# A change to a kernel

A Trainium2 kernel in raw Bass. Each change is traced through the code before it is run; then its result is given, and at the end why.

## The inputs

The reference program's inputs, by name, type and shape:

~~~text
x: float32 [32, 256, 256]
ctx_2048: float32 [32, 77, 512]
g_xattn: float32 [1]
g_ffn: float32 [1]
L0_xattn_w_qkv: float32 [768, 256]
L0_xattn_w_proj: float32 [256, 256]
L0_xattn_b_proj: float32 [256]
L0_ffn_router_gate: float32 [256, 8]
L0_ffn_gate_w: float32 [8, 256, 1024]
L0_ffn_up_w: float32 [8, 256, 1024]
L0_ffn_down_w: float32 [8, 1024, 256]
~~~

## The kernel

This version passes the check below. Parts that the changes do not touch are left out, as marked.

~~~python
import concourse.bass as bass
from concourse import mybir
from contextlib import ExitStack
F32, F16, BF16, I32, U16 = mybir.dt.float32, mybir.dt.float16, mybir.dt.bfloat16, mybir.dt.int32, mybir.dt.uint16
ALU = mybir.AluOpType
ACT = mybir.ActivationFunctionType
AX = mybir.AxisListType.X
B, N, C, NC = 32, 256, 256, 77
H, D = 16, 16
NK = NC + N
T = B * N
E, I, K = 8, 1024, 2
CAP = int(1.25 * ((T * K + E - 1) // E))
TS = 256
REGION = T + TS
NT = T * K // TS + E - 1
ROW = C + 4
WPIECE = 6 * 512
WS = 64.0
EPS = 1e-5
USES = [(3, "post", 0), (4, "post", 1), (5, "pre", 0), (6, "post", 2), (7, "post", 3), (8, "pre", 1),
        (9, "post", 4), (10, "pre", 2), (11, "pre", 3)]
PRE = sum(u[1] == "pre" for u in USES)
W_SLOTS = (1, 12, 13)
def uses_of(body):
    return [u for u in USES if (body >= 1 if u[1] == "post" else body < B - 1)]
def use(body, kind, k):
    if isinstance(body, int):
        before = sum(len(uses_of(b)) for b in range(-1, body))
        return before + [u[1:] for u in uses_of(body)].index((kind, k))
    return (body - 1) * len(USES) + len(uses_of(-1)) + len(uses_of(0)) + [u[1:] for u in USES].index((kind, k))
class At:
    def __init__(self, n, half, par):
        self.n, self.half, self.par = n, half, par
    def next(self):
        return At(self.n + 1, self.half + self.par, 1 - self.par)
    def prev(self):
        return At(self.n - 1, self.half - (1 - self.par), 1 - self.par)
def at(n):
    return At(n, n // 2, n % 2)
def settle(eng, waits_over):
    eng.sem_inc(waits_over, 1)
def wait(eng, sem, value):
    if isinstance(value, int) and value <= 0:
        return
    eng.wait_ge(sem, value)
def flamingo_block(nc, x, ctx_kT, ctx, g_xattn, g_ffn, wqkvT, wprojT, b_proj, router_w, gate_w, up_w, down_w, out):
    slots = nc.dram_tensor("slots", [E * REGION + TS, ROW], F32).ap()
    wsplit = nc.dram_tensor("wsplit", [E, 4, 128, WPIECE], F16).ap()
    q_turn = nc.dram_tensor("q_turn", [2, 8, D, 2, 2, 2 * N], F16).ap()
    k_turn = nc.dram_tensor("k_turn", [2, 8, D, 2, 2, 2 * NK], F16).ap()
    ctx_stack = ExitStack()
    with ctx_stack:
        def sb(name, shape, dt=F32):
            return ctx_stack.enter_context(nc.sbuf_tensor(name, shape, dt))
        def sem(name):
            return ctx_stack.enter_context(nc.semaphore(name))
        bank = [ctx_stack.enter_context(nc.psum_tensor(f"pair{i}", [128, 2, 512], F32)) for i in range(2)]
        ptx_ps = ctx_stack.enter_context(nc.psum_tensor("ptx_ps", [128, 512], F32))
        ptc_ps = ctx_stack.enter_context(nc.psum_tensor("ptc_ps", [128, 512], F32))
        o_ps = ctx_stack.enter_context(nc.psum_tensor("o_ps", [128, 512], F32))
        misc = ctx_stack.enter_context(nc.psum_tensor("misc", [128, 512], F32))
# ... lines 63 to 70 left out
        before = sb("before", [128, 8, 8])
# ... lines 72 to 94 left out
        ve2 = sb("ve2", [128, 2])
        rs1 = sb("rs1", [128, 2])
        rs2 = sb("rs2", [128, 2])
        xn = sb("xn", [128, 2, 256])
        xTh = sb("xTh", [128, 2, 256], F16)
        xTl = sb("xTl", [128, 2, 256], F16)
        qs = sb("qs", [128, 2, 2, N], F16)
        ks = sb("ks", [128, 2, 2, NK], F16)
        qst = sb("qst", [128, 2, 4, 2, N], F16)
        kst = sb("kst", [128, 2, 4, 2, NK], F16)
        vh = sb("vh", [128, 2, 3, H, D + 1], F16)
        vl = sb("vl", [128, 2, 3, H, D], F16)
        negmax = sb("negmax", [128, 2, 2])
        p = sb("p", [128, 2, 2, NK])
        p_high = p[:].bitcast(BF16)[:, :, :, 1:2 * NK:2]
        pl = sb("pl", [128, 2, 2, NK], F16)
        ptx = sb("ptx", [128, 2, 2, 2, 2, 128], U16)
        ptc = sb("ptc", [NC, 2, 2, 2, 128], U16)
        ident_b = sb("ident_b", [128, 128], BF16)
        ident_h = sb("ident_h", [128, 128], F16)
        rden = sb("rden", [128, 16])
        o = sb("o", [128, 2, 256])
        oTh = sb("oTh", [128, 2, 256], F16)
        oTl = sb("oTl", [128, 2, 256], F16)
        row = sb("row", [128, 2, 2, ROW])
        xn2T = sb("xn2T", [128, 2, 256])
        lmax = sb("lmax", [128, 2])
        lg = sb("lg", [128, 2, 8])
        ex = sb("ex", [128, 2, 8])
        esum = sb("esum", [128, 2])
        pr = sb("pr", [128, 2, 8])
        gt = sb("gt", [128, 2, 8, 8])
        eq = sb("eq", [128, 2, 8, 8])
        rank = sb("rank", [128, 2, 8])
        oh = sb("oh", [128, 2, 2, 8])
        ohp = sb("ohp", [128, 2, 2, 8])
        pg = sb("pg", [128, 2, 2])
        den = sb("den", [128, 2])
        gsel = sb("gsel", [128, 2, 2])
        sel = sb("sel", [128, 2, 8], F16)
        seen = sb("seen", [128, 8], F16)
# ... lines 136 to 197 left out
        s_dve = sem("dve_order")
# ... lines 199 to 216 left out
        turned, ptx_out, ptc_out = sem("probs_turned"), sem("ptx_out"), sem("ptc_out")
        pv_done, o_out = sem("pv_done"), sem("o_out")
        xn2t_ready, lg_ready, ex_ready, sel_ready, idx_ready = (
            sem("xn2t_ready"), sem("logits_ready"), sem("router_exp"), sem("sel_ready"), sem("idx_ready"))
# ... lines 221 to 232 left out
        def pre_use(b, k):
            return use(b.n - 1, "pre", k)
        def post_use(b, k):
            return use(b.n + 1, "post", k)
        def head_at(b, h, lag, heads, post, pre):
            n = h - lag
            if n < 0:
                return (b.prev(), n + H) if post else None
            if n >= H:
                return (b.next(), n - H) if pre else None
            return (b, n) if heads else None
        class Chain:
            def __init__(self, eng, s, after=None):
                self.eng, self.s, self.base, self.n, self.after = eng, s, 0, 0, after
            def __call__(self, ins):
                self.n += 1
                ins.then_inc(self.s, 1)
                self.eng.wait_ge(self.s, self.base + self.n)
                if self.after:
                    settle(self.eng, self.after)
            def rest(self):
                self.base, self.n = self.base + self.n, 0
        def batches(eng, body, chain=None):
            def part(*a):
                if chain:
                    chain.rest()
                body(*a)
            part(at(-1), False, False, True)
            part(at(0), True, False, True)
            part(at(1), True, True, True)
            part(at(2), True, True, True)
            if chain:
                chain.rest()
                start = chain.base
            with eng.Fori(1, (B - 2) // 2) as i:
                for j in (1, 2):
                    if chain:
                        chain.n = 0
                        chain.base = start + (i - 1) * (2 * chain.per) + (j - 1) * chain.per
                    body(At(2 * i + j, i + j // 2, j % 2), True, True, True)
                    if chain:
                        assert chain.n == chain.per, (chain.n, chain.per)
            if chain:
                chain.base, chain.n = start + (B - 4) * chain.per, 0
            part(at(B - 1), True, True, False)
            part(at(B), False, True, False)
        def tiles(eng, body, chain=None):
            def part(*a):
                if chain:
                    chain.rest()
                body(*a)
# ... lines 284 to 290 left out
            with eng.Fori(1, (NT - 1) // 2) as i:
                for j in (1, 2):
                    if chain:
                        chain.n = 0
                        chain.base = start + (i - 1) * (2 * chain.per) + (j - 1) * chain.per
                    body(At(2 * i + j, i + j // 2, j % 2))
                    if chain:
                        assert chain.n == chain.per, (chain.n, chain.per)
            if chain:
                chain.base, chain.n = start + (NT - 3) * chain.per, 0
            part(at(NT))
        block = ctx_stack.enter_context(nc.Block())
        @block.sync
        def _(sp):
            def load_batch(b):
                par = b.par
                wait(sp, xn_ready, b.n - 1)
                sp.dma_start(xb[:, par], x[bass.ds(b.n, 1)].rearrange("a (t p) c -> p (a t) c", p=128)).then_inc(s_x[par], 16)
                wait(sp, ctx_split, 2 * (b.n - 1))
                sp.dma_start(ckraw[:, par], ctx_kT[bass.ds(b.n, 1)].rearrange("a p c k -> p (a c) k")).then_inc(s_ck[par], 16)
                sp.dma_start(cvraw[:, par], ctx[bass.ds(b.n, 1), :, C:].rearrange("a k c -> k (a c)")).then_inc(s_cv[par], 16)
            def load_weights(b, e, q):
                wait(sp, w_split, 3 * (b.n - 1))
                for k, w in enumerate((gate_w, up_w)):
                    sp.dma_start(wst[:, b.par, k].rearrange("p (k c) -> p k c", k=2),
                                 w[bass.ds(e, 1), :, bass.ds(q * 256, 256)].rearrange("a (k p) c -> p (a k) c", p=128)
                                 ).then_inc(s_w[b.par], 16)
                sp.dma_start(wst[:, b.par, 2].rearrange("p (k c) -> p k c", k=2),
                             down_w[bass.ds(e, 1), bass.ds(q * 256, 256), :].rearrange("a (k p) c -> p (a k) c", p=128)
                             ).then_inc(s_w[b.par], 16)
            def stack(b):
                for step, turn_, made, stacks, saved, stacked in ((1, q_turn, qs, qst, q_saved, q_stacked),
# ... lines 323 to 327 left out
                    for s in (0, 1):
                        copies = turn_[b.par].rearrange("h d i j n -> (h d) i j n")
                        copies = copies[:, :, s] if step == 1 else copies[:, s]
                        sp.dma_start(copies, made[:, s].rearrange("p c n -> p (c n)").unsqueeze(1).to_broadcast(
                            [128, 2, 2 * (N if step == 1 else NK)])).then_inc(saved, 16)
                    wait(sp, pv_done, 16 * (b.n - 1))
                    settle(sp, sp_waits_over)
                    sp.wait_ge(saved, 32 * (b.n + 1))
                    sp.dma_start(stacks[:, b.par].rearrange("p a c n -> p a (c n)"),
                                 turn_[b.par].rearrange("(a h) d i j n -> (h d i j) a n", h=2)).then_inc(stacked[b.par], 16)
            def store_weights(b, e, q):
                sp.wait_ge(w_split, 3 * (b.n + 1))
                sp.dma_start(wsplit[bass.ds(e, 1), bass.ds(q, 1)].rearrange("a q p c -> p (a q c)"),
                             wout[:, b.par].rearrange("p s c -> p (s c)")).then_inc(s_wst[b.par], 16)
            def load_residual(b):
                wait(sp, s_xst[b.par], 16 * b.half)
                wait(sp, row_ready, b.n - 1)
                sp.dma_start(xr[:, b.par], x[bass.ds(b.n, 1)].rearrange("a (t p) c -> p (a t) c", p=128)).then_inc(s_xr[b.par], 16)
            def store_x1(b):
                sp.wait_ge(x1_ready, b.n + 1)
                sp.dma_start(out[bass.ds(b.n * N, N)].rearrange("(t p) c -> p t c", p=128), xr[:, b.par]).then_inc(s_xst[b.par], 16)
# ... lines 349 to 364 left out
            def step(b, q0, q2):
                load_batch(b.next().next())
                store_x1(b.prev())
                load_residual(b.next())
                stack(b.next())
                store_weights(b, *q0)
                load_weights(b.next().next(), *q2)
# ... lines 372 to 391 left out
            def load_tile(t):
                e = nc.values_load(tabs[0:1, 0, bass.ds(t.n, 1)], engines=(mybir.EngineType.SP,), min_val=0, max_val=E - 1,
                                   skip_runtime_bounds_check_because="the table is clipped")
                r0 = nc.values_load(tabs[0:1, 1, bass.ds(t.n, 1)], engines=(mybir.EngineType.SP,), min_val=0, max_val=E * REGION,
                                    skip_runtime_bounds_check_because="the table is clipped")
                new = nc.values_load(tabs[0:1, 2, bass.ds(t.n, 1)], engines=(mybir.EngineType.SP,), min_val=0, max_val=1,
                                     skip_runtime_bounds_check_because="it is a comparison's result")
                wait(sp, gf_ready, t.n - 1)
                sp.dma_start(xe[:, t.par], slots[bass.ds(r0, TS)].rearrange("(s p) c -> p s c", p=128)).then_inc(s_xe[t.par], 16)
                wait(sp, y_filled, t.n - 1)
                sp.dma_start(wb[:, t.par], wsplit[bass.ds(e, 1)].rearrange("a q p c -> p (a q) c"),
                             cond=new).then_inc(s_wl[t.par], 16)
# ... lines 404 to 413 left out
        def _(pool):
# ... lines 415 to 437 left out
            def body(b, heads, post, pre):
                nb, lb = b.next(), b.prev()
                for h in range(H):
                    if heads:
                        g = b.n * H + h
                        pool.wait_ge(expd, g + 1)
                        wait(pool, turned, g - 1)
                        pool.tensor_tensor(pl[:, h % 2], p[:, h % 2], p_high[:, h % 2], ALU.subtract).then_inc(plow, 1)
                    if pre and h == 0:
                        pool.wait_ge(ve1_ready, nb.n + 1)
                        pool.tensor_tensor(rs1[:], ve1[:], mhalf[:], ALU.pow).then_inc(rs1_ready, 1)
                    if pre and h in (2, 3):
                        if h == 2:
                            wait(pool, k_saved, 32 * nb.n)
                        else:
                            wait(pool, pv_done, 16 * (nb.n - 1))
                        src, high, low_, loaded, made = (
                            (ckraw[:, nb.par], ks[:, 0, :, 0:NC], ks[:, 1, :, 0:NC], s_ck, s_kh) if h == 2 else
                            (cvraw[:, nb.par].rearrange("p (h d) -> p h d", h=H), vh[0:NC, nb.par, 0, :, 0:D],
                             vl[0:NC, nb.par, 0], s_cv, s_vh))
                        pool.wait_ge(loaded[nb.par], 16 * (nb.half + 1))
                        settle(pool, pool_waits_over)
                        pool.tensor_copy(high, src).then_inc(made, 1)
                        pool.wait_ge(made, nb.n + 1)
                        pool.tensor_tensor(low_, src, high, ALU.subtract).then_inc(ctx_split, 1)
                    if post and h == 4:
                        pool.wait_ge(ve2_ready, lb.n + 1)
                        pool.tensor_tensor(rs2[:], ve2[:], mhalf[:], ALU.pow).then_inc(rs2_ready, 1)
                    if post and 11 <= h < 15:
                        c, t = (h - 11) // 2, (h - 11) % 2
                        pool.wait_ge(idx_ready, lb.n + 1)
                        settle(pool, pool_waits_over)
                        pool.indirect_dma_start(out=slots[:], out_offset=bass.IndirectOffsetOnAxis(ap=idx[:, lb.par, c, t:t + 1], axis=0),
                                                in_=row[:, lb.par, t], in_offset=None).then_inc(s_scat[lb.par], 16)
            batches(pool, body)
            pool.wait_ge(s_padi, 2)
            for e in range(E):
                for s in (0, 1):
                    pool.indirect_dma_start(out=slots[:], out_offset=bass.IndirectOffsetOnAxis(ap=padi[:, s, e:e + 1], axis=0),
                                            in_=padrow[:, s], in_offset=None).then_inc(s_pads, 16)
            pool.wait_ge(s_dummy, 32)
            for par in (0, 1):
                pool.wait_ge(s_xst[par], 16 * B // 2)
            def add_tile(t):
                pool.wait_ge(y_out, t.n + 1)
                wait(pool, s_add, 32 * t.n)
                settle(pool, pool_waits_over)
                for s in (0, 1):
                    pool.indirect_dma_start(out=out[:], out_offset=bass.IndirectOffsetOnAxis(ap=toki[:, t.par, s:s + 1], axis=0),
                                            in_=y[:, t.par, s], in_offset=None, compute_op=ALU.add).then_inc(s_add, 16)
# ... lines 488 to 493 left out
        def _(act):
# ... lines 495 to 497 left out
            def ctx_out(b, h):
                g = b.n * H + h
                act.wait_ge(turned, g + 1)
                wait(act, pv_done, g - 1)
                act.copy(ptc[:, h % 2].rearrange("p s t q -> p (s t q)"), ptc_ps[0:NC].bitcast(U16)[:, 0:512]).then_inc(ptc_out, 1)
            def body(b, heads, post, pre):
                nb, lb = b.next(), b.prev()
                for h in range(H):
                    if bh := head_at(b, h, 2, heads, post, pre):
                        ctx_out(*bh)
                    if heads:
                        g = b.n * H + h
                        act.wait_ge(maxed, g + 1)
                        wait(act, turned, g - 1)
                        for t in (0, 1):
                            last = act.activation(p[:, h % 2, t], bank[h % 2][:, t, 0:NK], ACT.Exp,
                                                  bias=negmax[:, h % 2, t:t + 1])
                        last.then_inc(expd, 1)
                    for slot, kind, k in USES:
                        if slot != h or not (post if kind == "post" else pre):
                            continue
                        if kind == "post" and k in (0, 2):
                            act.wait_ge(filled, post_use(lb, k) + 1)
                        if kind == "post" and k == 0:
                            act.copy(oTh[:].rearrange("p k t -> p (k t)"), misc[:]).then_inc(ot_hi, 1)
                        if kind == "post" and k == 2:
                            act.copy(xn2T[:].rearrange("p k t -> p (k t)"), misc[:]).then_inc(emptied, 1)
                        if kind == "post" and k == 3:
                            act.wait_ge(lg_ready, lb.n + 1)
                            act.activation(ex[:], lg[:], ACT.Exp).then_inc(ex_ready, 1)
                        if kind == "pre":
                            act.wait_ge(filled, pre_use(nb, k) + 1)
                            if k == 1:
                                wait(act, q_saved, 32 * nb.n)
                            if k == 2:
                                wait(act, k_saved, 32 * nb.n)
                            dst, src = (
                                (xTh[:].rearrange("p k t -> p (k t)"), misc[:]) if k == 0 else
                                (qs[:, 0].rearrange("p c t -> p (c t)"), misc[:]) if k == 1 else
                                (ks[:, 0, :, NC:NK], misc[:].rearrange("p (c t) -> p c t", c=2)) if k == 2 else
                                (vh[:, nb.par, 1:3, :, 0:D], misc[:].rearrange("p (t h d) -> p t h d", t=2, h=H)))
                            act.copy(dst, src).then_inc(pre_hi, 1)
                    if heads and h in W_SLOTS:
                        n = W_SLOTS.index(h)
                        if n == 0:
                            act.wait_ge(s_w[b.par], 48 * (b.half + 1))
                            wait(act, s_wst[b.par], 16 * b.half)
                        act.mul(wout[:, b.par, n], wst[:, b.par, n], WS).then_inc(w_high, 1)
            batches(act, body)
            def turned_high(t):
                act.wait_ge(et_filled, t.n + 1)
                act.copy(eTh[:, t.par].rearrange("p k t -> p (k t)"), misc[:]).then_inc(et_hi, 1)
            def high(t, c):
                u = t.n * 8 + c
                act.wait_ge(mult_done, u + 1)
                act.copy(hh[:, c % 4], h32[:, c % 2]).then_inc(hhi_done, 1)
# ... lines 554 to 572 left out
        def _(pe):
            def mm(out_, l, r, start, stop, **kw):
                return pe.matmul(out_, l, r, start=start, stop=stop, **kw)
            def three(dst, lh, ll, rh, rl):
                for n, (l, r) in enumerate(((lh, rh), (ll, rh), (lh, rl))):
                    for k in (0, 1):
                        last = mm(dst, l(k), r(k), n == 0 and k == 0, n == 2 and k == 1)
                return last
            def turn(src, width=128):
                for k in (0, 1):
                    for t in (0, 1):
                        last = pe.transpose(misc[:, k * 256 + t * 128:k * 256 + t * 128 + 128],
                                            src(t, k), ident[:])
                return last
            def scores(b, h):
                g = b.n * H + h
                wait(pe, expd, g - 1)
                c, pair, rows = h // 8, h % 8 // 2, slice(64 * (h % 2), 64 * (h % 2) + 64)
                for t in (0, 1):
                    last = mm(bank[h % 2][:, t, 0:NK], qst[rows, b.par, pair, c, t * 128:t * 128 + 128],
                              kst[rows, b.par, pair, c], True, True)
                last.then_inc(scored, 1)
            def turn_probs(b, h):
                g = b.n * H + h
                pe.wait_ge(plow, g + 1)
                wait(pe, ptx_out, g)
                wait(pe, ptc_out, g)
                for s, (src, i_, dt) in enumerate(((p_high, ident_b, BF16), (pl[:], ident_h, F16))):
                    cdst, xdst = ptc_ps[0:NC].bitcast(dt), ptx_ps[:].bitcast(dt)
                    for t in (0, 1):
                        pe.transpose(cdst[:, (s * 2 + t) * 128:(s * 2 + t) * 128 + 128], src[:, h % 2, t, 0:NC], i_[:])
                        for k in (0, 1):
                            at_ = ((s * 2 + k) * 2 + t) * 128
                            last = pe.transpose(xdst[:, at_:at_ + 128], src[:, h % 2, t, NC + k * 128:NC + k * 128 + 128], i_[:])
                last.then_inc(turned, 1)
            def values(b, h):
                g = b.n * H + h
                pe.wait_ge(ptx_out, g + 1)
                pe.wait_ge(ptc_out, g + 1)
                if h % 8 == 0:
                    wait(pe, o_out, 2 * b.n + h // 8)
                if h == 0:
                    pe.wait_ge(emptied, pre_use(b, 3) + 1)
                par = h % 2
                for t in (0, 1):
                    at_ = ((h % 8) * 2 + t) * 17
                    whole, plain = o_ps[:, at_:at_ + 17], o_ps[:, at_:at_ + 16]
                    for k in range(3):
                        n = NC if k == 0 else 128
                        hi, lo = ((ptc[:, par, s, t] if k == 0 else ptx[:, par, s, k - 1, t]).bitcast(dt)
                                  for s, dt in ((0, BF16), (1, F16)))
                        mm(whole, hi, vh[0:n, b.par, k, h], k == 0, False)
                        mm(plain, hi, vl[0:n, b.par, k, h], False, False)
                        last = mm(whole, lo, vh[0:n, b.par, k, h], False, k == 2)
                last.then_inc(pv_done, 1)
            def pre_step(b, k):
                wait(pe, emptied, pre_use(b, k))
                if k == 0:
                    pe.wait_ge(xn_ready, b.n + 1)
                    last = turn(lambda t, c: xn[:, t, c * 128:c * 128 + 128])
                elif k < 3:
                    w = wq if k == 1 else wk
                    for c in (0, 1):
                        last = three(misc[:, c * 256:c * 256 + 256],
                                     lambda kk: w[:, 0, kk, c * 128:c * 128 + 128],
                                     lambda kk: w[:, 1, kk, c * 128:c * 128 + 128],
                                     lambda kk: xTh[:, kk, :], lambda kk: xTl[:, kk, :])
                else:
                    for t in (0, 1):
                        last = three(misc[:, t * 256:t * 256 + 256],
                                     lambda kk: xTh[:, kk, t * 128:t * 128 + 128],
                                     lambda kk: xTl[:, kk, t * 128:t * 128 + 128],
                                     lambda kk: wv[:, 0, kk, :], lambda kk: wv[:, 1, kk, :])
                last.then_inc(filled, 1)
            def post_step(b, k):
                wait(pe, emptied, post_use(b, k))
                if k == 0:
                    pe.wait_ge(o_out, 2 * b.n + 2)
                    last = turn(lambda t, c: o[:, t, c * 128:c * 128 + 128])
                elif k == 1:
                    for t in (0, 1):
                        dst = misc[:, t * 256:t * 256 + 256]
                        for n, (l, s) in enumerate(((oTh, 0), (oTl, 0), (oTh, 1))):
                            for c in (0, 1):
                                mm(dst, l[:, c, t * 128:t * 128 + 128], wp[:, s, c, :], n == 0 and c == 0, False)
                        mm(dst, ones16[0:1, :], bp[:, 0, :], False, False)
                        last = mm(dst, ones16[0:1, :], bp[:, 1, :], False, True)
                elif k == 2:
                    pe.wait_ge(row_ready, b.n + 1)
                    last = turn(lambda t, c: row[:, b.par, t, c * 128:c * 128 + 128])
                elif k == 3:
                    for t in (0, 1):
                        for c in (0, 1):
                            last = mm(misc[:, t * 8:t * 8 + 8], xn2T[:, c, t * 128:t * 128 + 128], rout[:, c, :], c == 0, c == 1)
                else:
                    pe.wait_ge(sel_ready, b.n + 1)
                    mm(misc[:, 0:8], tri[:], sel[:, 0], True, False)
                    mm(misc[:, 0:8], ones16[:], seen[:], False, True)
                    mm(misc[:, 8:16], tri[:], sel[:, 1], True, False)
                    mm(misc[:, 8:16], ones16[:], seen[:], False, False)
                    last = mm(misc[:, 8:16], ones16[:], sel[:, 0], False, True)
                last.then_inc(filled, 1)
            pe.wait_ge(s_made, 1)
            pe.wait_ge(s_pmade, 2)
            def body(b, heads, post, pre):
                nb, lb = b.next(), b.prev()
                for h in range(H):
                    if bh := head_at(b, h, -1, heads, post, pre):
                        if h + 1 == H:
                            pe.wait_ge(q_stacked[nb.par], 16 * (nb.half + 1))
                            pe.wait_ge(k_stacked[nb.par], 16 * (nb.half + 1))
                            pe.wait_ge(ctx_split, 2 * (nb.n + 1))
                        scores(*bh)
                    for slot, kind, k in USES:
                        if slot == h and kind == "post" and post:
                            post_step(lb, k)
                        if slot == h and kind == "pre" and pre:
                            pre_step(nb, k)
                    if bh := head_at(b, h, 2, heads, post, False):
                        values(*bh)
                    if bh := head_at(b, h, 1, heads, post, False):
                        turn_probs(*bh)
            batches(pe, body)
            pe.wait_ge(s_cnt_in, 1)
            mm(misc[:, 0:8], ones16[:], seen[:], True, True).then_inc(s_cnt, 1)
            pe.wait_ge(idx_ready, B)
            for i in range(4):
                last = pe.transpose(o_ps[:, i * 128:i * 128 + 128], gall[:, i * 16:i * 16 + 16, :].rearrange("p t e -> p (t e)"), ident[:])
            last.then_inc(s_gt, 1)
            def summed(n):
                pe.wait_ge(s_cnt_in, n + 2)
                mm(ptx_ps[:, 0:1], same_expert[:], count[:], True, True).then_inc(s_count, 1)
            with pe.Fori(0, 30) as i:
                summed(i)
            summed(30)
            with pe.Fori(0, 14) as i:
                summed(i + 31)
            pe.wait_ge(s_limin, 1)
            mm(ptx_ps[:, 8:24], ones32[0:8, :], diag[:].rearrange("p a e -> p (a e)"), True, True).then_inc(s_lim, 1)
            def turn_tile(t):
                pe.wait_ge(s_xe[t.par], 16 * (t.half + 1))
                wait(pe, et_lo, t.n)
                turn(lambda s, c: xe[:, t.par, s, c * 128:c * 128 + 128]).then_inc(et_filled, 1)
            def weights(t, part, low, c, k=0):
                off = (low * 3 + part) * 512
                if part < 2:
                    off += k * 256 + (c % 2) * 128
                    return wb[:, t.par, c // 2, off:off + 128]
                off += (c % 2) * 256
                return wb[:, t.par, c // 2, off:off + 256]
            def gate_up(t, c):
                u = t.n * 8 + c
                wait(pe, mult_done, u - 3)
                for part in (0, 1):
                    last = three(bank[c % 4 // 2][:, c % 2, part * TS:part * TS + TS],
                                 lambda k: weights(t, part, 0, c, k), lambda k: weights(t, part, 1, c, k),
                                 lambda k: eTh[:, t.par, k, :], lambda k: eTl[:, t.par, k, :])
                last.then_inc(gu_filled, 1)
            y_ps = (ptc_ps, o_ps)
            def down(t, c):
                u = t.n * 8 + c
# ... lines 734 to 737 left out
                for s in (0, 1):
                    rows = slice(s * 128, s * 128 + 128)
                    dst = y_ps[t.par][:, s * 256:s * 256 + 256]
                    mm(dst, hh[:, c % 4, rows], weights(t, 2, 0, c), c == 0 and s == 0, False, skip_group_check=True)
                    mm(dst, hl[:, c % 4, rows], weights(t, 2, 0, c), False, False, skip_group_check=True)
                    last = mm(dst, hh[:, c % 4, rows], weights(t, 2, 1, c), False, c == 7, skip_group_check=True)
                if c == 7:
                    last.then_inc(y_filled, 1)
            def tile(t):
# ... lines 747 to 752 left out
                for c in range(8):
                    if not last:
                        if c == 0:
                            pe.wait_ge(et_lo, t.n + 1)
                            pe.wait_ge(s_wl[t.par], 16 * (t.half + 1))
                        gate_up(t, c)
                    if c < 2 and not zero:
# ... lines 760 to 766 left out
        def _(dve):
            link = Chain(dve, s_dve)
            bc = lambda a, n, shape: a.unsqueeze(n).to_broadcast(shape)
            dve.wait_ge(s_pmade, 2)
            link(dve.tensor_copy(ident_b[:], ident[:]))
# ... lines 772 to 787 left out
            link(dve.tensor_scalar(wraw[:, :, 0:256], wraw[:, :, 0:256], D ** -0.5, None, ALU.mult))
            for w, src in ((wq, wraw[:, :, 0:256]), (wk, wraw[:, :, 256:512]), (wv, wraw[:, :, 512:768]), (wp, praw[:])):
                link(dve.tensor_copy(w[:, 0], src))
                link(dve.tensor_tensor(w[:, 1], src, w[:, 0], ALU.subtract))
            link(dve.tensor_copy(bp[:, 0], braw[:]))
            dve.tensor_tensor(bp[:, 1], braw[:], bp[:, 0], ALU.subtract).then_inc(s_made, 1)
            dve.wait_ge(s_tanh, 2)
            link(dve.tensor_scalar(bitf[:], tgf[:], 1.0 / (WS * WS), None, ALU.mult))
            link(dve.tensor_copy(tgf[:], bitf[:]))
            def norm_stats(src, mv, ve, ready):
                for t in (0, 1):
                    link(dve.bn_stats(stats[:, t], src[:, t]))
                    settle(dve, dve_waits_over)
                for t in (0, 1):
                    link(dve.bn_aggr(mv[:, t], stats[:, t]))
                    settle(dve, dve_waits_over)
                dve.tensor_scalar(ve[:], mv[:, :, 1], EPS, None, ALU.add).then_inc(ready, 1)
            def ptx_evac(b, h):
                g = b.n * H + h
                dve.wait_ge(turned, g + 1)
                wait(dve, pv_done, g - 1)
                dve.tensor_copy(ptx[:, h % 2].rearrange("p s k t q -> p (s k t q)"), ptx_ps[:].bitcast(U16)).then_inc(ptx_out, 1)
            def row_max(b, h):
                g = b.n * H + h
                dve.wait_ge(scored, g + 1)
                wait(dve, expd, g - 1)
                dve.tensor_reduce(negmax[:, h % 2], bank[h % 2][:, :, 0:NK], AX, ALU.max, negate=True).then_inc(maxed, 1)
            def o_evac(b, half):
                dve.wait_ge(pv_done, b.n * H + 8 * half + 8)
                src = o_ps[:, 0:272].rearrange("p (u d) -> p u d", d=17)
                link(dve.reciprocal(rden[:].unsqueeze(2), src[:, :, 16:17]))
                dst = o[:].rearrange("p t (h d) -> p h t d", h=H)[:, 8 * half:8 * half + 8]
                dve.tensor_tensor(dst, src[:, :, 0:16].rearrange("p (h t) d -> p h t d", t=2),
                                  bc(rden[:].rearrange("p (h t) -> p h t", t=2), 3, [128, 8, 2, 16]), ALU.mult).then_inc(o_out, 1)
            def low(b, k):
                dve.wait_ge(pre_hi, b.n * PRE + k + 1)
                pair = misc[:].rearrange("p (c t) -> p c t", c=2)
                lo, src, hi = (
                    (xTl[:], pair, xTh[:]) if k == 0 else
                    (qs[:, 1], pair, qs[:, 0]) if k == 1 else
                    (ks[:, 1, :, NC:NK], pair, ks[:, 0, :, NC:NK]) if k == 2 else
                    (vl[:, b.par, 1:3], misc[:].rearrange("p (t h d) -> p t h d", t=2, h=H), vh[:, b.par, 1:3, :, 0:D]))
                dve.tensor_tensor(lo, src, hi, ALU.subtract).then_inc(emptied, 1)
            def route(b):
                par = b.par
                dve.wait_ge(ex_ready, b.n + 1)
                link(dve.tensor_reduce(esum[:], ex[:], AX, ALU.add))
                link(dve.reciprocal(esum[:], esum[:]))
                link(dve.tensor_tensor(pr[:], ex[:], bc(esum[:], 2, [128, 2, 8]), ALU.mult))
                mine, other = bc(pr[:], 3, [128, 2, 8, 8]), bc(pr[:], 2, [128, 2, 8, 8])
                dve.tensor_tensor(gt[:], other, mine, ALU.is_gt)
                link(dve.tensor_tensor(eq[:], other, mine, ALU.is_equal))
                link(dve.tensor_tensor(eq[:], eq[:], bc(before[:], 1, [128, 2, 8, 8]), ALU.mult))
                link(dve.tensor_tensor(gt[:], gt[:], eq[:], ALU.add))
                link(dve.tensor_reduce(rank[:], gt[:], AX, ALU.add))
                for c in (0, 1):
                    dve.tensor_scalar(oh[:, c], rank[:], float(c), None, ALU.is_equal)
                link(dve.tensor_scalar(sel[:], rank[:], 1.0, None, ALU.is_le))
                dve.tensor_tensor(ohp[:, 0], oh[:, 0], pr[:], ALU.mult).then_inc(sel_ready, 1)
                link(dve.tensor_tensor(ohp[:, 1], oh[:, 1], pr[:], ALU.mult))
            def gates_of(b):
                par = b.par
                link(dve.tensor_reduce(pg[:], ohp[:], AX, ALU.add))
                link(dve.tensor_tensor(den[:], pg[:, 0], pg[:, 1], ALU.add))
                link(dve.tensor_scalar(den[:], den[:], 1e-9, None, ALU.add))
                link(dve.reciprocal(den[:], den[:]))
                link(dve.tensor_tensor(gsel[:], pg[:], bc(den[:], 1, [128, 2, 2]), ALU.mult))
                dve.tensor_copy(row[:, par, :, C + 1:C + 3].rearrange("p t c -> p c t"), gsel[:])
                link(dve.tensor_tensor(ohp[:, 0], ohp[:, 0], ohp[:, 1], ALU.add))
                link(dve.tensor_tensor(gall[:, bass.ds(2 * b.n, 2)], ohp[:, 0], bc(den[:], 2, [128, 2, 8]), ALU.mult))
                link(dve.tensor_tensor(ohp[:, 1], oh[:, 0], bc(iota8[:], 1, [128, 2, 8]), ALU.mult))
                link(dve.tensor_reduce(row[:, par, :, C + 3:C + 4].rearrange("p t a -> p (t a)"), ohp[:, 1], AX, ALU.add))
                link(dve.tensor_copy(row[:, par, :, C], tok_of[:]))
                dve.tensor_copy(idx[:, b.par], idxf[:]).then_inc(idx_ready, 1)
                link(dve.tensor_scalar(tok_of[:], tok_of[:], float(N), None, ALU.add))
            def place(b):
                dve.wait_ge(filled, post_use(b, 4) + 1)
                link(dve.tensor_tensor(pos[:], misc[:, 0:16].rearrange("p (t e) -> p t e", t=2), bc(region_at[:], 1, [128, 2, 8]), ALU.add))
                link(dve.tensor_tensor(seen[:], seen[:], sel[:, 0], ALU.add))
                link(dve.tensor_tensor(seen[:], seen[:], sel[:, 1], ALU.add))
                for c in (0, 1):
                    link(dve.tensor_tensor(ohq[:, c], oh[:, c], pos[:], ALU.mult))
                link(dve.tensor_reduce(idxf[:], ohq[:], AX, ALU.add))
            def body(b, heads, post, pre):
                nb, lb = b.next(), b.prev()
                for h in range(H):
                    if post and h == 2:
                        o_evac(lb, 1)
                    if heads and h == 10:
                        o_evac(b, 0)
                    if bh := head_at(b, h, 2, heads, post, False):
                        ptx_evac(*bh)
                    if bh := head_at(b, h, -1, heads, False, pre):
                        row_max(*bh)
                    if pre and h == 0:
                        dve.wait_ge(s_x[nb.par], 16 * (nb.half + 1))
                        norm_stats(xb[:, nb.par], mv1, ve1, ve1_ready)
                    if pre and h == 2:
                        dve.wait_ge(rs1_ready, nb.n + 1)
                        for t in (0, 1):
                            last = dve.tensor_scalar(xn[:, t], xb[:, nb.par, t], mv1[:, t, 0:1], rs1[:, t:t + 1], ALU.subtract, ALU.mult)
                        last.then_inc(xn_ready, 1)
                    if post and h == 5:
                        dve.wait_ge(rs2_ready, lb.n + 1)
                        wait(dve, s_scat[lb.par], 64 * lb.half)
                        for t in (0, 1):
                            last = dve.tensor_scalar(row[:, lb.par, t, 0:C], xr[:, lb.par, t], mv2[:, t, 0:1], rs2[:, t:t + 1], ALU.subtract, ALU.mult)
                        last.then_inc(row_ready, 1)
                    if post and h == 8:
                        route(lb)
                    if post and h == 10:
                        gates_of(lb)
                    for slot, kind, k in USES:
                        if slot != h or not (post if kind == "post" else pre):
                            continue
                        if kind == "pre":
                            low(nb, k)
                        elif k == 0:
                            dve.wait_ge(ot_hi, lb.n + 1)
                            dve.tensor_tensor(oTl[:].rearrange("p k t -> p (k t)"), misc[:], oTh[:].rearrange("p k t -> p (k t)"),
                                              ALU.subtract).then_inc(emptied, 1)
                        elif k == 1:
                            dve.wait_ge(filled, post_use(lb, 1) + 1)
                            dve.wait_ge(s_xr[lb.par], 16 * (lb.half + 1))
                            xrow = xr[:, lb.par].rearrange("p t c -> p (t c)")
                            dve.scalar_tensor_tensor(xrow, misc[:], tgx[:, 0:1], xrow, ALU.mult, ALU.add).then_inc(x1_ready, 1)
                            dve.wait_ge(x1_ready, lb.n + 1)
                            dve.sem_inc(emptied, 1)
                            norm_stats(xr[:, lb.par], mv2, ve2, ve2_ready)
                        elif k == 3:
                            dve.wait_ge(filled, post_use(lb, 3) + 1)
                            mlg = misc[:, 0:16].rearrange("p (t e) -> p t e", t=2)
                            link(dve.tensor_reduce(lmax[:], mlg, AX, ALU.max))
                            dve.tensor_tensor(lg[:], mlg, bc(lmax[:], 2, [128, 2, 8]), ALU.subtract).then_inc(lg_ready, 1)
                            dve.wait_ge(lg_ready, lb.n + 1)
                            dve.sem_inc(emptied, 1)
                        elif k == 4:
                            place(lb)
                            dve.sem_inc(emptied, 1)
                    if heads and h in W_SLOTS:
                        n = W_SLOTS.index(h)
                        dve.wait_ge(w_high, 3 * b.n + n + 1)
                        dve.scalar_tensor_tensor(wout[:, b.par, 3 + n], wst[:, b.par, n], WS, wout[:, b.par, n],
                                                 ALU.mult, ALU.subtract).then_inc(w_split, 1)
            link.per = 37
            batches(dve, body, link)
            link.rest()
            dve.sem_inc(s_cnt_in, 1)
            dve.wait_ge(s_cnt, 1)
            link(dve.tensor_copy(cnt[:], misc[:, 0:8]))
            for s in (0, 1):
                link(dve.tensor_tensor(padf[:, s], cnt[:], region_at[:], ALU.add))
                link(dve.tensor_scalar(padf[:, s], padf[:, s], slot_num[:, s:s + 1], None, ALU.add))
                dve.tensor_copy(padi[:, s], padf[:, s]).then_inc(s_padi, 1)
            link(dve.tensor_scalar(nti[:], cnt[:], float(TS - 1), None, ALU.add))
            link(dve.tensor_scalar(nti[:], nti[:], TS.bit_length() - 1, None, ALU.logical_shift_right))
            link(dve.tensor_copy(ntf[:], nti[:]))
            link(dve.tensor_tensor_scan(tend[:], ones32[:, 0:8], ntf[:], 0.0, ALU.mult, ALU.add))
            shape = [128, NT + 1, 8]
            link(dve.tensor_tensor(tcmp[:], bc(tnum[:], 2, shape), bc(tend[:], 1, shape), ALU.is_ge))
            link(dve.tensor_tensor(tcmp2[:], tcmp[:], bc(ntf[:], 1, shape), ALU.mult))
            link(dve.tensor_reduce(texp[:], tcmp[:], AX, ALU.add))
            link(dve.tensor_reduce(tbase[:], tcmp2[:], AX, ALU.add))
            link(dve.tensor_tensor(tbase[:], tnum[:], tbase[:], ALU.subtract))
            link(dve.tensor_scalar(tbase[:], tbase[:], float(TS), None, ALU.mult))
# ... lines 953 to 959 left out
            dve.wait_ge(s_gt, 1)
            link(dve.tensor_copy(gT[:], o_ps[:]))
            link(dve.memset(thr[:], 0))
            link(dve.memset(bit[:], 1 << 29))
# ... lines 964 to 999 left out
            link(dve.tensor_copy(lim[:].rearrange("p a e -> p (a e)"), ptx_ps[:, 8:24]))
            link(dve.tensor_tensor(tcmp[:], bc(texp[:], 2, shape), bc(iota8[:], 1, shape), ALU.is_equal))
            for a, dst in ((0, thr_t), (1, cut_t)):
                link(dve.tensor_tensor(tcmp2[:], tcmp[:], bc(lim[:, a], 1, shape), ALU.mult))
                link(dve.tensor_reduce(dst[:], tcmp2[:], AX, ALU.add))
            dve.sem_inc(s_limits_ok, 1)
            link.rest()
            def turned_low(t):
                dve.wait_ge(et_hi, t.n + 1)
                dve.tensor_tensor(eTl[:, t.par].rearrange("p k t -> p (k t)"), misc[:], eTh[:, t.par].rearrange("p k t -> p (k t)"),
                                  ALU.subtract).then_inc(et_lo, 1)
            def low_h(t, c):
                dve.wait_ge(hhi_done, t.n * 8 + c + 1)
                dve.tensor_tensor(hl[:, c % 4], h32[:, c % 2], hh[:, c % 4], ALU.subtract).then_inc(hlo_done, 1)
            def y_evac(t):
                dve.wait_ge(y_filled, t.n + 1)
                for s in (0, 1):
                    last = dve.tensor_scalar(y[:, t.par, s], y_ps[t.par][:, s * 256:s * 256 + 256], gf[:, t.par, s:s + 1], None, ALU.mult)
                last.then_inc(y_out, 1)
            y_ps = (ptc_ps, o_ps)
            def gates(t):
                par = t.par
# ... lines 1022 to 1037 left out
            def tile(t):
# ... lines 1039 to 1043 left out
                for c in range(8):
# ... lines 1045 to 1057 left out
                    if c == 4 and not last:
                        turned_low(t.next())
            link.per = 9
            tiles(dve, tile, link)
def kernel(x, ctx_2048, g_xattn, g_ffn, L0_xattn_w_qkv, L0_xattn_w_proj, L0_xattn_b_proj,
# ... lines 1063 to 1074 left out
    arrays = {n: np.ascontiguousarray(a) for n, a in arrays.items()}
    nc = bacc.Bacc("TRN2", target_bir_lowering=False, num_devices=1)
    args = [nc.dram_tensor(n, a.shape, mybir.dt.from_np(a.dtype), kind="ExternalInput").ap() for n, a in arrays.items()]
    out = nc.dram_tensor("out", (T + TS, C), F32, kind="ExternalOutput").ap()
# ... lines 1079 to 1082 left out
~~~

## The check

Each version is built for the chip and then run in the instruction-level simulator with its race detector on. The run must end, and the outputs must be finite and agree with the reference within bounds. A version can fail by a data race, a semaphore race, a deadlock, NaN or inf, wrong values, a read of memory that it has not written, or a refusal by the build. The simulator fills memory that was never written with NaN and refuses most reads of bytes that still belong to an earlier tile. The race detector takes semaphore waits and drains, with what follows from them, as order. Queue order serves between TensorE's matmuls and transposes, except in the row-tile case below; on another engine it does not order a compute instruction's write after an earlier compute instruction's read, whatever the distance. It also counts as data races, when nothing orders them, two engines on one PSUM bank and 32-partition quadrant, reads included; two matmuls from different row tiles of one tiling mode into one bank and quadrant; and two Pool instructions in which different Q7 cores both read or both write the same 16 partitions, the cores being counted from each operand's start partition. A wait on an engine's compute instruction covers its earlier compute instructions. Most reads of SBUF or PSUM bytes last written under another tensor's name are refused, padding included.

## Change 1, to the kernel above

~~~diff
--- before.py
+++ after.py
@@ -18,8 +18,8 @@
 WPIECE = 6 * 512
 WS = 64.0
 EPS = 1e-5
-USES = [(3, "post", 0), (4, "post", 1), (5, "pre", 0), (6, "post", 2), (7, "post", 3), (8, "pre", 1),
-        (9, "post", 4), (10, "pre", 2), (11, "pre", 3)]
+USES = [(3, "pre", 0), (4, "post", 0), (5, "post", 1), (6, "pre", 1), (7, "post", 2), (8, "post", 3),
+        (9, "pre", 2), (10, "post", 4), (11, "pre", 3)]
 PRE = sum(u[1] == "pre" for u in USES)
 W_SLOTS = (1, 12, 13)
 def uses_of(body):
@@ -112,7 +112,7 @@
         ptc = sb("ptc", [NC, 2, 2, 2, 128], U16)
         ident_b = sb("ident_b", [128, 128], BF16)
         ident_h = sb("ident_h", [128, 128], F16)
-        rden = sb("rden", [128, 16])
+        rden = sb("rden", [128, 8])
         o = sb("o", [128, 2, 256])
         oTh = sb("oTh", [128, 2, 256], F16)
         oTl = sb("oTl", [128, 2, 256], F16)
@@ -460,11 +460,11 @@
                         pool.tensor_copy(high, src).then_inc(made, 1)
                         pool.wait_ge(made, nb.n + 1)
                         pool.tensor_tensor(low_, src, high, ALU.subtract).then_inc(ctx_split, 1)
-                    if post and h == 4:
+                    if post and h == 5:
                         pool.wait_ge(ve2_ready, lb.n + 1)
                         pool.tensor_tensor(rs2[:], ve2[:], mhalf[:], ALU.pow).then_inc(rs2_ready, 1)
-                    if post and 11 <= h < 15:
-                        c, t = (h - 11) // 2, (h - 11) % 2
+                    if post and h >= 12:
+                        c, t = (h - 12) // 2, h % 2
                         pool.wait_ge(idx_ready, lb.n + 1)
                         settle(pool, pool_waits_over)
                         pool.indirect_dma_start(out=slots[:], out_offset=bass.IndirectOffsetOnAxis(ap=idx[:, lb.par, c, t:t + 1], axis=0),
@@ -609,8 +609,8 @@
                 g = b.n * H + h
                 pe.wait_ge(ptx_out, g + 1)
                 pe.wait_ge(ptc_out, g + 1)
-                if h % 8 == 0:
-                    wait(pe, o_out, 2 * b.n + h // 8)
+                if h % 4 == 0:
+                    wait(pe, o_out, 4 * b.n + h // 4 - 1)
                 if h == 0:
                     pe.wait_ge(emptied, pre_use(b, 3) + 1)
                 par = h % 2
@@ -647,7 +647,7 @@
             def post_step(b, k):
                 wait(pe, emptied, post_use(b, k))
                 if k == 0:
-                    pe.wait_ge(o_out, 2 * b.n + 2)
+                    pe.wait_ge(o_out, 4 * b.n + 4)
                     last = turn(lambda t, c: o[:, t, c * 128:c * 128 + 128])
                 elif k == 1:
                     for t in (0, 1):
@@ -688,7 +688,7 @@
                             post_step(lb, k)
                         if slot == h and kind == "pre" and pre:
                             pre_step(nb, k)
-                    if bh := head_at(b, h, 2, heads, post, False):
+                    if bh := head_at(b, h, 3, heads, post, False):
                         values(*bh)
                     if bh := head_at(b, h, 1, heads, post, False):
                         turn_probs(*bh)
@@ -812,13 +812,13 @@
                 dve.wait_ge(scored, g + 1)
                 wait(dve, expd, g - 1)
                 dve.tensor_reduce(negmax[:, h % 2], bank[h % 2][:, :, 0:NK], AX, ALU.max, negate=True).then_inc(maxed, 1)
-            def o_evac(b, half):
-                dve.wait_ge(pv_done, b.n * H + 8 * half + 8)
-                src = o_ps[:, 0:272].rearrange("p (u d) -> p u d", d=17)
+            def o_evac(b, g):
+                dve.wait_ge(pv_done, b.n * H + 4 * g + 4)
+                src = o_ps[:, g % 2 * 136:g % 2 * 136 + 136].rearrange("p (u d) -> p u d", d=17)
                 link(dve.reciprocal(rden[:].unsqueeze(2), src[:, :, 16:17]))
-                dst = o[:].rearrange("p t (h d) -> p h t d", h=H)[:, 8 * half:8 * half + 8]
+                dst = o[:].rearrange("p t (h d) -> p h t d", h=H)[:, 4 * g:4 * g + 4]
                 dve.tensor_tensor(dst, src[:, :, 0:16].rearrange("p (h t) d -> p h t d", t=2),
-                                  bc(rden[:].rearrange("p (h t) -> p h t", t=2), 3, [128, 8, 2, 16]), ALU.mult).then_inc(o_out, 1)
+                                  bc(rden[:].rearrange("p (h t) -> p h t", t=2), 3, [128, 4, 2, 16]), ALU.mult).then_inc(o_out, 1)
             def low(b, k):
                 dve.wait_ge(pre_hi, b.n * PRE + k + 1)
                 pair = misc[:].rearrange("p (c t) -> p c t", c=2)
@@ -871,10 +871,10 @@
             def body(b, heads, post, pre):
                 nb, lb = b.next(), b.prev()
                 for h in range(H):
-                    if post and h == 2:
-                        o_evac(lb, 1)
-                    if heads and h == 10:
-                        o_evac(b, 0)
+                    if post and h == 3:
+                        o_evac(lb, 3)
+                    if heads and h in (7, 11, 15):
+                        o_evac(b, h // 4 - 1)
                     if bh := head_at(b, h, 2, heads, post, False):
                         ptx_evac(*bh)
                     if bh := head_at(b, h, -1, heads, False, pre):
@@ -887,15 +887,15 @@
                         for t in (0, 1):
                             last = dve.tensor_scalar(xn[:, t], xb[:, nb.par, t], mv1[:, t, 0:1], rs1[:, t:t + 1], ALU.subtract, ALU.mult)
                         last.then_inc(xn_ready, 1)
-                    if post and h == 5:
+                    if post and h == 6:
                         dve.wait_ge(rs2_ready, lb.n + 1)
                         wait(dve, s_scat[lb.par], 64 * lb.half)
                         for t in (0, 1):
                             last = dve.tensor_scalar(row[:, lb.par, t, 0:C], xr[:, lb.par, t], mv2[:, t, 0:1], rs2[:, t:t + 1], ALU.subtract, ALU.mult)
                         last.then_inc(row_ready, 1)
-                    if post and h == 8:
+                    if post and h == 9:
                         route(lb)
-                    if post and h == 10:
+                    if post and h == 11:
                         gates_of(lb)
                     for slot, kind, k in USES:
                         if slot != h or not (post if kind == "post" else pre):
@@ -929,7 +929,7 @@
                         dve.wait_ge(w_high, 3 * b.n + n + 1)
                         dve.scalar_tensor_tensor(wout[:, b.par, 3 + n], wst[:, b.par, n], WS, wout[:, b.par, n],
                                                  ALU.mult, ALU.subtract).then_inc(w_split, 1)
-            link.per = 37
+            link.per = 39
             batches(dve, body, link)
             link.rest()
             dve.sem_inc(s_cnt_in, 1)
~~~

### Trace

1. Hunks in order.
- `USES`: new order of the `misc` uses, pre0@3, post0@4, post1@5, pre1@6, post2@7, post3@8, pre2@9, post4@10, pre3@11. Touches the counts on `filled` and `emptied`.
- `rden` goes from [128,16] to [128,8].
- Pool: `rs2` moves to h=5; the scatters move to h=12..15 with c=(h-12)//2, t=h%2.
- PE `values`: the `o_out` wait is at h%4==0 with value `4*b.n + h//4 - 1`. Touches bank `o_ps`.
- PE `post_step` k=0: waits `o_out >= 4*b.n+4`.
- PE body: the lag of `values` goes from 2 to 3.
- DVE `o_evac(b, g)`: four heads per call, columns `g%2*136` to +136 of `o_ps`, waits `pv_done >= 16n+4g+4`.
- DVE body: `o_evac` at h=3 (lb, g=3) and at h=7, 11, 15 (g=0, 1, 2).
- DVE: the `row` write moves to 6, `route` to 9, `gates_of` to 11.
- `link.per` goes from 37 to 39.

2. Chain count. `o_evac` holds one `link`. A full body had two calls and now has four, so 37+2=39. The other moved blocks keep their links. The assert `chain.n == chain.per` holds.

3. Shapes. 136 columns = 8 groups of 17, so `src` is [128,8,17]. `rden.unsqueeze(2)` is [128,8,1] and matches `src[:, :, 16:17]`. `dst` is [128,4,2,16], as is the broadcast. Head h writes at `((h%8)*2+t)*17`: heads 0..3 use columns 0..135, heads 4..7 use 136..271, heads 8..11 use 0..135 again. `g%2*136` picks the matching block. Only one tensor input is in PSUM. The operands are legal and the indices are right.

4. Progress of the `o_ps` handshake, body b.n=0 (heads, pre). PE runs `values(0, h-3)` at iteration h, so `pv_done` is h-2 after iteration h.
- DVE at h=7: `o_evac(0,0)` needs `pv_done >= 4`, given by values(0,3) at PE iteration 6. That needs `ptx_out >= 4`, from ptx_evac(0,3) at DVE h=5. It is met.
- g=1 at h=11 needs 8: values(0,7), PE iteration 10. g=2 at h=15 needs 12: values(0,11), iteration 14.
- g=3 at h=3 of body 1 needs 16: values(0,15), PE iteration 2 of body 1.
- `post_step(lb,0)` at slot 4 needs `o_out >= 4`, given at DVE h=3.
In the last body, `at(B)`, PE runs values(31,13..15) at iterations 0..2 through `head_at` with post. No cycle appears here.

5. Does lag 3 let `ptx` or `ptc` be overwritten early? `ptx_evac(g)` and `ctx_out(g)` write parity h%2 after `wait(.., pv_done, g-1)`, which means values(g-2), the last reader of that parity, is complete. ptx_evac(g) sits at DVE iteration g+2 and values(g-2) at PE iteration g+1. turn_probs(g+1) at PE iteration g+2 needs `ptx_out >= g+1`, which is ptx_evac(g); in that iteration PE first runs values(g-1), which needs only `ptx_out >= g`. The overwrite is guarded and the chain advances.

6. Is the DVE read of `o_ps` kept apart from PE writes to `o_ps`? `o_ps` is [128,512] fp32, 2 KiB per partition, one bank, and both engines use all 128 partitions.
- Before the change, values(b,8) waited `o_out >= 2n+1`, the evacuation of heads 0..7, so PE stayed off the bank for the whole read.
- Now `o_evac(0,0)` reads columns 0..135 after `pv_done >= 4`. values(0,4), at PE iteration 7, calls `wait(pe, o_out, 0 + 1 - 1)`; the value is 0 and no wait is emitted. It writes columns 136..169 of the same bank.
- Middle trip, b.n=5, h=8: the wait is 21, which is evacuation g=0 of that batch. values(5,8) writes 0..33 while `o_evac(5,1)` may read 136..271. The wait always covers the group before the one being read, so it guards the same bytes only.

7. Does another semaphore order `o_evac(0,0)` against values(0,4)?
- Read before write: values(0,4) waits `ptx_out >= 5`, from ptx_evac(0,4) at DVE h=6, which precedes `o_evac(0,0)` at h=7. `ptc_out >= 5` comes from ctx_out(0,4) at ACT h=6, likewise earlier. Before it on PE in iteration 7, scores(0,8) waits `expd >= 7` (ACT h=6, resting on row_max(0,6) at DVE h=5); slot 7 is a post use and is skipped in body 0. In iteration 6, pre_step(1,1) waits for the `emptied` of pre0, DVE h=3. Nothing PE has waited for lies at or after DVE h=7.
- Write before read: DVE at `o_evac(0,0)` waits `pv_done >= 4`, and its earlier waits include `turned >= 5` (PE iteration 5), `scored >= 8` (iteration 6) and `pre_hi` (slot 6). None reaches PE iteration 7.
So the reciprocal's read and the matmuls of values(0,4) are unordered in one bank and quadrant. The Trainium skill, page "PSUM — Partial Sum Buffer", states that two engines on one bank and quadrant collide even at disjoint columns, and that guarding must be by bank, not address. The check counts this pair as a data race.

8. Could something fail earlier in the new `USES` order? Body -1 has pre uses only: pre0 at slot 3 needs `xn_ready >= 1`, from DVE h=2, after `rs1_ready` from Pool h=0. All three engines and `use()` read the same list, so the counts follow it. `post_use` and `pre_use` are unchanged, and pre3 stays last at slot 11. Bodies -1 and 0 reach h=7 without a stall.

9. Post chain in full bodies. post1 at DVE h=5 gives `ve2_ready`; Pool h=5 gives `rs2_ready`; DVE h=6 writes `row`; PE slot 7 waits `row_ready`. post3 at slot 8 gives `lg_ready` and `ex_ready`; `route` at h=9 gives `sel_ready` for PE slot 10; `place` at h=10 writes `idxf` before `gates_of` at h=11 gives `idx_ready` for Pool h=12. The scatters cover (c,t) = (0,0), (0,1), (1,0), (1,1), four times 16, which matches `64 * lb.half`. Each step shifted by one slot together, so the dependencies point forward.

10. `rden` reuse: the reciprocal of call g+1 overwrites `rden` after the multiply of call g. A `link` wait on a later DVE instruction covers that multiply when one falls between the calls. In body 0, between h=7 and h=11, there are no post blocks and so no links, but DVE waits `pv_done >= 8`. values(0,7) does not wait on `o_out >= 1`. ptx_evac(0,5) follows the multiply on DVE at h=7, and values(0,5) waits `ptx_out >= 6`, so `pv_done >= 8` covers it through PE. This one closes. Some waits of `stack` are left out and are not judged.

11. Weighing. The build should accept the version: the count is 39, shapes match and `rden` shrinks. No deadlock shows in steps 4, 5, 8 and 9. The first fault is the one of step 7: in batch 0, DVE's read of `o_ps` columns 0..135 and PE's writes to columns 136..169 share a bank with no ordering wait, and this repeats for every group of four heads. It follows from the waits themselves, on every schedule. The forecast is a data race, a PSUM bank conflict on `o_ps`.

Verdict before the run: it fails with a data race (chance of passing: 4 in 100).

### Result

The version failed with a data race.

~~~text
PsumBankConflict: PSUM bank conflict (core 0): DVE READ(o_ps) and the earlier PE WRITE(o_ps) both use PSUM bank 6, partitions 0-31, and nothing orders them: the earlier instruction is PE instruction #230 and engine DVE is only synchronized with PE instructions through #204.
Prior Instruction I-2841 :  PE Matmult out=[dt.float32@o_ps_set+153:[[512, 128], [1, 17]]] in=[dt.float16@vh_set+68:[[1632, 77], [1, 17]], dt.float16@ptc_set+384:[[1024, 77], [1, 128]]] start_tensor_calc=False stop_tensor_calc=False tile_size=(128, 128) tile_position=(0, 0) 
Current Instruction I-8084 : DVE Reciprocal wait:S[pv_done]>=4 out=[dt.float32@rden_set:[[8, 128], [1, 8]]] in=[dt.float32@o_ps_set+16:[[512, 128], [17, 8]]]  update:S[dve_order]++1
~~~

## Trying a fix

Step 7 found this: the Reciprocal under `pv_done>=4` reads `o_ps` from +16, while PE #230 writes +153 (head 4, t=1), beyond #204. The `- 1` set it off. All eight banks are taken, so `values` must wait for every earlier group's evacuation.

~~~diff
--- before.py
+++ after.py
@@ -611,5 +611,5 @@
                 pe.wait_ge(ptc_out, g + 1)
                 if h % 4 == 0:
-                    wait(pe, o_out, 4 * b.n + h // 4 - 1)
+                    wait(pe, o_out, 4 * b.n + h // 4)
                 if h == 0:
                     pe.wait_ge(emptied, pre_use(b, 3) + 1)
~~~

Each group's first matmul now follows the multiply of the group before, so PE stays off the bank during both DVE reads. The new risk is deadlock: PE iterations 3, 7, 11 and 15 wait for `o_evac` at the start of the same DVE slot, which needs values only from the iteration before. Counts stay at 39. A second fault among the moved uses, or in left-out waits, remains possible but less likely. Chance of passing: 87 in 100.

The patched version passed the check.

The patched version passed, which confirms the cause and that the new wait makes no deadlock; it was not run on a chip. The patch cures the fault: `values` now waits for the evacuation reading the bank. It gives up the overlap of that read with the next group's matmuls, so the alternating columns `g % 2 * 136` no longer serve one. The other hunks stay in place; none was tested alone.

## Why change 1 failed

The Trainium skill, "PSUM — Partial Sum Buffer", gives the deciding rule: two engines may not use one bank and quadrant unordered, even at different addresses. Before the change, `values` waited `o_out >= 2 * b.n + h // 8`, the last evacuation to read the bank.

A chip would be harmed whenever the two overlap in time (not run): that page reports `PSUM_COLLISION`, status 1004, and wrong data for colliding readers.

The trace in hindsight. The forecast was right. Steps 6 and 7 decided it: they named the pair in the message and tested the waits in both directions.

Step 11 says "this repeats for every group of four heads". It holds for 127 of the 128 groups: group 3 of batch 31 is evacuated in `at(B)`, where `heads` is false and no later `values` follows.

The patched version keeps the `USES` order, lag 3, the shifted post chain, the four evacuations per batch and the count of 39. Its pass supports steps 2, 3, 5, 8 and 9 in the simulator. Step 4's progress holds with the stricter wait as well.

Step 10 left the omitted waits of `stack` unjudged. Step 8 rested on them without saying so: PE waits `q_stacked` and `k_stacked` before the `scores` of head 0. The first run bore step 8 out by reaching `values` of head 4.

To carry over. When a PSUM evacuation is split into column blocks so that matmuls can fill one block while another is read, check whether the blocks lie in one bank and quadrant. If they do, a matmul into them must be ordered with the evacuation of the other block, here by waiting for it; a wait for the last reader of its own columns alone is not enough.
